# A change to a kernel

A Trainium2 kernel in Tile. Each change is traced through the code before it is run; then its result is given, and at the end why.

## The inputs

From the reference program:

~~~python
kernel_name = 'mk_adaln_attn_ffn_d2_seqx_r4_74af43'
~~~

The reference program's inputs, by name, type and shape:

~~~text
x: float32 [4, 512, 512]
fside_BxSxS_0: float32 [4, 512, 512]
cond_512: float32 [4, 128]
L0_cond_w: float32 [512]
L0_cond_u: float32 [512]
L0_attn_in_proj_w: float32 [2320, 512]
L0_attn_conv_w: float32 [1280, 4]
L0_attn_conv_b: float32 [1280]
L0_attn_dt_bias: float32 [16]
L0_attn_A_log: float32 [16]
L0_attn_D_skip: float32 [16]
L0_attn_norm_w: float32 [1024]
L0_attn_out_proj_w: float32 [512, 1024]
L0_cond2_w: float32 [512]
L0_cond2_u: float32 [512]
L0_ffn_gate_w: float32 [8, 512]
L0_ffn_gate_b: float32 [8]
L0_ffn_w1: float32 [8, 1024, 512]
L0_ffn_b1: float32 [8, 1024]
L0_ffn_w2: float32 [8, 512, 512]
L0_ffn_b2: float32 [8, 512]
L1_cond_w: float32 [512]
L1_cond_u: float32 [512]
L1_attn_w_q: float32 [512, 2048]
L1_attn_w_kv: float32 [512, 1024]
L1_attn_w_dense: float32 [2048, 512]
L1_cond2_w: float32 [512]
L1_cond2_u: float32 [512]
L1_ffn_gate_w: float32 [1408, 512]
L1_ffn_up_w: float32 [1408, 512]
L1_ffn_down_w: float32 [512, 1408]
L1_ffn_gate_s: float32 [1408]
L1_ffn_up_s: float32 [1408]
L1_ffn_down_s: float32 [512]
~~~

## The kernel

This version passes the check below. Parts that the changes do not touch are left out, as marked.

~~~python
from contextlib import ExitStack
import numpy as np
import concourse.bass as bass
import concourse.tile as tile
from concourse import mybir
from concourse.masks import make_identity
from concourse._compat import with_exitstack
F32 = mybir.dt.float32
F32R = mybir.dt.float32r
I32 = mybir.dt.int32
U32 = mybir.dt.uint32
AF = mybir.ActivationFunctionType
ALU = mybir.AluOpType
AX = mybir.AxisListType
PSUM = bass.MemoryType.PSUM
DRAM = bass.MemoryType.DRAM
P = 128
B, T, C = 4, 512, 512
NC = C // P
NT = T // P
# ... lines 21 to 26 left out
E, I = 8, 512
NI = I // P
CAP = B * T
BLK = 256
NBLK = 2 * B * T // BLK + E - 1
DUMP = E * CAP
ROWS_MOE = DUMP + BLK
W1W = NC * 2 * P
WEW = W1W + C
ALPHA = 1.702
HEADS, GROUPS, KVC = 16, 4, 128
HPG = HEADS // GROUPS
SCALE = KVC ** -0.5
MASKED = -1.0e30
INTER = 1408
NFF = INTER // P
RECIP_SCALE = -float(np.log(2.0)) / 2**23
RECIP_BIAS = float(np.log(2.0)) * (127.0 - 0.0430)
_COLS = [
# ... lines 46 to 51 left out
    ("b1", E * 2 * NI),
    ("gate_b", 1),
    ("gate_s", NFF),
    ("up_s", NFF),
# ... lines 56 to 71 left out
def block_kernel(ctx: ExitStack, tc: tile.TileContext, a: dict, out: bass.AP):
    nc = tc.nc
    const = ctx.enter_context(tc.tile_pool(name="const", bufs=1))
    dram = ctx.enter_context(tc.tile_pool(name="dram", bufs=1, space=DRAM))
    def banks(stack, name, **tags):
        assert sum(tags.values()) <= 8
        pool = stack.enter_context(
            tc.tile_pool(name=name, bufs=1, space=PSUM, reuse_waits="tile")
        )
        return lambda tag, name: pool.tile([P, 512], F32, tag=tag, name=name, bufs=tags[tag])
    def put_hi(eng, hi, src):
        if eng == "a":
            nc.scalar.copy(hi, src)
        elif eng == "v":
            nc.vector.tensor_copy(hi, src)
        else:
            nc.gpsimd.tensor_scalar(hi, src, 1.0, 1.0, ALU.mult, ALU.mult)
    def put_lo(eng, lo, src, hi):
        e = nc.vector if eng == "v" else nc.gpsimd
        e.tensor_tensor(lo, src, hi.bitcast(F32), ALU.subtract)
# ... lines 92 to 95 left out
    cols = const.tile([P, NCOLS], F32, name="cols")
    nc.sync.dma_start(out=cols, in_=a["cols"])
    rows = const.tile([P, NROWS], F32, name="rows")
    nc.scalar.dma_start(out=rows, in_=a["rows"].partition_broadcast(P))
    def col(name, i=0, n=1):
        lo = _COL[name][0] + i
        return cols[:, lo : lo + n]
# ... lines 103 to 105 left out
    ident = const.tile([P, P], F32, name="ident")
    make_identity(nc, ident)
    ones = const.tile([P, P], F32, name="ones")
    nc.gpsimd.memset(ones, 1.0)
    def triangle(name, op, step):
        t = const.tile([P, P], F32, name=name)
        nc.gpsimd.affine_select(out=t, in_=ones, compare_op=op, fill=0.0, base=0,
                                pattern=[[step, P]], channel_multiplier=-step)
        return t
# ... lines 115 to 137 stand in the diff
    decay = const.tile([P, 4 * NC, B], F32, name="decay")
    nc.vector.tensor_tensor(
        decay,
        ew.unsqueeze(2).to_broadcast([P, 4 * NC, B]),
        tf_dec.unsqueeze(1).to_broadcast([P, 4 * NC, B]),
        ALU.mult,
    )
    negA = const.tile([P, NH], F32, name="negA")
    nc.scalar.activation(negA, row("A_log"), AF.Exp)
    nc.vector.tensor_scalar(negA, negA, -1.0, None, ALU.mult)
    def scratch(name, shape):
        return dram.tile(shape, F32, name=name)
    x1d = [scratch(f"x1d_{b}", [P, NC, T]) for b in range(B)]
    gd = {(l, b): scratch(f"gd{l}_{b}", [P, NC, T]) for l in range(4) for b in range(B)}
    wxd = [scratch(f"wxd_{m}", [P, 2, NC, P]) for m in range(NCV)]
# ... lines 153 to 165 stand in the diff
    class Row:
        pass
    def gate_unit(ls, b, cc):
        n = len(ls)
        kt = wk.tile([P, T], F32, tag="kt", name="kt", bufs=2)
        nc.sync.dma_start(out=kt, in_=a["fT"][cc * P : (cc + 1) * P, b, :])
        def weights(name, u):
            e = wk.tile([P, 2, T], F32, tag=name, name=name)
            if u is None:
# ... lines 175 to 177 left out
            nc.scalar.activation(e[:, 0, :], e[:, 1, :], AF.Exp)
# ... lines 179 to 181 left out
        f = wk.tile([P, 2, 2, T], F32, tag="wf", name="wf")
        r = wk.tile([P, 2, T], F32, tag="wr", name="wr")
        for i, l in enumerate(ls):
            lc = l * NC + cc
            d1 = decay[:, lc, b : b + 1]
            db = d1.to_broadcast([P, T])
# ... lines 188 to 191 left out
            nc.vector.scalar_tensor_tensor(
                f[:, :, i, : T - 1], r[:, :, 1:], d1, f[:, :, i, : T - 1], ALU.mult, ALU.add
            )
            eu = weights("eu", col("wkv_u", lc))
# ... lines 196 to 198 left out
        nc.scalar.activation(
            q, den.bitcast(I32), AF.Exp, scale=RECIP_SCALE, bias=c_log[:, b : b + 1]
        )
        nc.gpsimd.tensor_tensor(den, den, q, ALU.mult)
        nc.gpsimd.tensor_tensor(num, num, q, ALU.mult)
        nc.scalar.activation(q, den, AF.Square, scale=c_inv[:, b : b + 1], bias=1.0)
        nc.scalar.activation(q, q, AF.Square, bias=0.5)
        nc.vector.scalar_tensor_tensor(
            num, den, c_two[:, b : b + 1], num, ALU.subtract, ALU.mult
        )
        for i, l in enumerate(ls):
# ... lines 210 to 219 stand in the diff
            if todo:
                gate_unit(*todo.pop(0))
    def load_gate(pool, l, b, cc, bufs=2):
        g = pool.tile([P, T], F32, tag="gl", name="gl", bufs=bufs)
        nc.sync.dma_start(out=g, in_=gd[l, b][:, cc, :])
        return g
    def gated(th, x, g):
# ... lines 227 to 240 stand in the diff
        bank = banks(ph, "ps_ssm", inp=2, seg=2, tp=2, acc=2)
        pump(NC)
        b1s = wp.tile([P, E, 2, NI], F32, name="b1s")
        b1v = col("b1", 0, E * 2 * NI).rearrange("p (e g j) -> p e g j", e=E, g=2)
# ... lines 245 to 252 stand in the diff
        nc.gpsimd.memset(before, 1.0)
# ... lines 254 to 260 stand in the diff
        wdt = wp.tile([P, 2, NC * NH], F32R, name="wdt")
        raw_split(wdt, a["wdt"], NC * NH, "a", "v")
        def conv_weights(b, m):
            w = wp.tile([P, 2, NC * P], F32R, tag="wx", name="wx", bufs=3)
            if b == 0:
                raw_split(w, a["wx"][m], NC * P, "a", "g")
                nc.sync.dma_start(out=wxd[m].rearrange("p a k c -> p a (k c)"), in_=w.bitcast(F32))
            else:
                nc.sync.dma_start(out=w.bitcast(F32), in_=wxd[m].rearrange("p a k c -> p a (k c)"))
            return w.rearrange("p a (k c) -> p a k c", c=P)
        def z_weights(b, j, t2):
            w = wp.tile([P, 2, NC * ZW], F32R, tag="wz", name="wz", bufs=2)
# ... lines 273 to 278 left out
        def out_weights(fresh, k2):
            w = wp.tile([P, 2, C], F32, tag="wo", name="wo", bufs=2)
            if fresh:
                nc.sync.dma_start(out=w, in_=a["wo"][:, k2 * 2 : k2 * 2 + 2, :])
                for k in range(2):
                    nc.scalar.activation(
                        w[:, k, :], w[:, k, :], AF.Copy, scale=col("norm_w", k2 * 2 + k)
# ... lines 286 to 290 left out
        def time_steps(h):
            w = wdt.rearrange("p a (k h) -> p a k h", h=NH)
            pt = bank("inp", "pt")
            for k in range(NC):
                mm3(pt[:NH, :], (w[:, 0, k, :], w[:, 1, k, :]), (h[:, 0, k, :], h[:, 1, k, :]),
                    k == 0, k == NC - 1)
            dtT = sm.tile([NH, T], F32, tag="rowsT", name="dtT")
            nc.scalar.copy(dtT, pt[:NH, :])
            pdt = bank("inp", "pdt")
            for t in range(NT):
                nc.tensor.transpose(
                    pdt[:, t * NH : (t + 1) * NH], dtT[:, t * P : (t + 1) * P], ident[:NH, :NH]
                )
            n = NT * NH
            def small(name):
                return sm.tile([P, n], F32, tag=name, name=name)
            v = small("dtv")
            nc.vector.tensor_tensor(
                v.rearrange("p (t h) -> p t h", h=NH),
                pdt[:, :n].rearrange("p (t h) -> p t h", h=NH),
                row("dt_bias").unsqueeze(1).to_broadcast([P, NT, NH]),
                ALU.add,
            )
            z = small("dtz")
            nc.vector.scalar_tensor_tensor(z, v, -1.0, v, ALU.mult, ALU.min)
            nc.scalar.activation(z, z, AF.Exp)
            w = small("dtw")
            nc.vector.tensor_scalar(w, z, 2.0, None, ALU.add)
            nc.vector.reciprocal(w, w)
            nc.vector.tensor_tensor(w, w, z, ALU.mult)
            w2 = small("dtw2")
            nc.vector.tensor_tensor(w2, w, w, ALU.mult)
            p = small("dtp")
# ... lines 324 to 333 left out
            nc.vector.tensor_tensor(
                dA, dt, negA.unsqueeze(1).to_broadcast([P, NT, NH]), ALU.mult
            )
            return dt, dA
        def conv_chunk(h, b, m):
            w = conv_weights(b, m)
            pc = bank("inp", "pc")
# ... lines 341 to 343 left out
            acc = sm.tile([P, T], F32, tag="cv", name="cv", bufs=2)
            nc.scalar.activation(
                acc, pc, AF.Identity, bias=col("conv_b", m), scale=col("conv_w", m * KC + KC - 1)
            )
            for s in range(1, KC):
                nc.vector.scalar_tensor_tensor(
                    acc[:, s:],
                    pc[:, : T - s],
                    col("conv_w", m * KC + KC - 1 - s),
# ... lines 353 to 357 left out
            res = sm.tile([P, T], F32, tag=tag, name=f"xc{m}", bufs=bufs)
            nc.scalar.activation(res, acc, AF.Silu)
            return res
        def z_gates(h, b, t2):
            zs = sm.tile([P, 2, DI], F32, tag="zs", name="zs", bufs=2)
            for j in range(NZ):
                w = z_weights(b, j, t2)
                pz = bank("inp", "pz").rearrange("p (t c) -> p t c", c=ZW)
                for i in range(2):
                    tok = slice((t2 * 2 + i) * P, (t2 * 2 + i + 1) * P)
                    for k in range(NC):
                        mm3(pz[:, i, :], (h[:, 0, k, tok], h[:, 1, k, tok]),
                            (w[:, 0, k, :], w[:, 1, k, :]), k == 0, k == NC - 1)
                nc.scalar.activation(zs[:, :, j * ZW : (j + 1) * ZW], pz, AF.Silu)
            return zs
        def heads(ap16, hh):
# ... lines 374 to 481 stand in the diff
                xg = sm.tile([P, T], F32, tag="xg", name="xg", bufs=2)
                nc.sync.dma_start(out=xg, in_=a["xT"][cc * P : (cc + 1) * P, b, :])
                hf = gated(xg, xg, load_gate(sm, 0, b, cc))
                put_hi("a", h[:, 0, cc, :], hf)
                put_lo("g", h[:, 1, cc, :], hf, h[:, 0, cc, :])
            v = Row()
            v.Bc = conv_chunk(h, b, NDI)
            v.Cc = conv_chunk(h, b, NDI + 1)
            v.dt, v.dA = time_steps(h)
# ... lines 491 to 496 left out
        def tile_in(v, t):
            tok = slice(t * P, (t + 1) * P)
            pe = bank("tp", "pe")
            for i, m in enumerate((tri_le, tri_gt, ones)):
# ... lines 501 to 504 left out
            nc.scalar.activation(v.ex.rearrange("p a h -> p (a h)"), pe[:, : 3 * NH], AF.Exp)
            pcb = bank("tp", "pcb")
            nc.tensor.matmul(pcb[:, :P], lhsT=v.Bc[:, tok], rhs=v.Cc[:, tok], start=True, stop=True)
            nc.tensor.transpose(pcb[:, P : 2 * P], v.Bc[:, tok], ident)
# ... lines 509 to 511 left out
            nc.scalar.copy(v.bt, pcb[:, P : 2 * P])
# ... lines 513 to 515 left out
            for hh in range(2):
                pxt = bank("tp", "pxt")
                for j in range(4):
                    nc.tensor.transpose(
                        pxt[:, j * P : (j + 1) * P], v.xc[hh * 4 + j][:, tok], ident
# ... lines 521 to 527 left out
                v.xdt.append(xdt)
                if t < NT - 1:
# ... lines 530 to 533 left out
                    v.xdd.append(xdd)
        def tile_half(v, t, hh):
            tok = slice(t * P, (t + 1) * P)
            first, last = t == 0, t == NT - 1
            ch = slice(hh * 512, (hh + 1) * 512)
            y, xdt = v.y[:, ch], v.xdt[hh]
            pyd = bank("acc", "pyd")
            for q in range(2):
                h0 = hh * 8 + q * 4
                r = sm.tile([P, 4, P], F32, tag="r", name="r", bufs=2)
                for i in range(4):
                    nc.scalar.activation(
                        r[:, i, :], tri_le, AF.Copy, scale=v.dA[:, t, h0 + i : h0 + i + 1]
# ... lines 547 to 556 left out
                for i in range(4):
                    hd = slice((q * 4 + i) * HD, (q * 4 + i + 1) * HD)
# ... lines 559 to 562 left out
            if not first:
                pyo = bank("acc", "pyo")
                nc.tensor.matmul(pyo, lhsT=v.Cc[:, tok], rhs=v.st[hh], start=True, stop=True)
# ... lines 566 to 568 left out
            if not last:
# ... lines 570 to 572 left out
                if first:
                    nc.scalar.copy(st, pst)
# ... lines 575 to 583 left out
        def tile_out(b, t, y, ss):
            tok = slice(t * P, (t + 1) * P)
# ... lines 586 to 592 left out
            for _ in range(3):
# ... lines 594 to 596 left out
            nc.scalar.activation(y, y, AF.Copy, scale=rs)
            yT = sm.tile([P, NDI, P], F32, tag="yT", name="yT")
            for hh in range(2):
                pyt = bank("tp", "pyt")
                for j in range(4):
                    c0 = (hh * 4 + j) * P
                    nc.tensor.transpose(pyt[:, j * P : (j + 1) * P], y[:, c0 : c0 + P], ident)
                nc.scalar.copy(
# ... lines 605 to 611 left out
                    nc.tensor.matmul(
                        po[:, m, :],
                        lhsT=wo[:, k % 2, m * P : (m + 1) * P],
                        rhs=yT[:, k, :],
                        start=(k == 0 and m == 0),
                        stop=(k == NDI - 1 and m == NC - 1),
                    )
            xs = sm.tile([P, NC, P], F32, tag="xs", name="xs")
# ... lines 620 to 625 stand in the diff
        next(parts)
        pump(2)
        done = None
        ahead = None
# ... lines 630 to 645 stand in the diff
                    ahead = next(parts)
            if b + 1 < B:
# ... lines 648 to 654 stand in the diff
        def small(name, shape):
            return sm.tile([P, *shape], F32, name=name)
        n_e = small("n_e", [E])
        nc.vector.tensor_tensor(n_e, base, first_row, ALU.subtract)
        steps = small("steps", [CAP // BLK])
        nc.gpsimd.iota(steps, pattern=[[BLK, CAP // BLK]], base=0, channel_multiplier=0,
                       allow_small_or_imprecise_dtypes=True)
        full = small("full", [E, CAP // BLK])
        nc.vector.tensor_tensor(
            full,
            n_e.unsqueeze(2).to_broadcast([P, E, CAP // BLK]),
            steps.unsqueeze(1).to_broadcast([P, E, CAP // BLK]),
            ALU.is_gt,
        )
        nb = small("nb", [E])
        nc.vector.tensor_reduce(nb, full, AX.X, ALU.add)
        upto = small("upto", [E, E])
        nc.gpsimd.memset(upto, 1.0)
        nc.gpsimd.affine_select(out=upto, in_=upto, compare_op=ALU.is_ge, fill=0.0, base=0,
                                pattern=[[1, E], [-1, E]], channel_multiplier=0)
        nc.vector.tensor_tensor(upto, upto, nb.unsqueeze(1).to_broadcast([P, E, E]), ALU.mult)
        cum = small("cum", [E])
        nc.vector.tensor_reduce(cum, upto, AX.X, ALU.add)
        ib = small("ib", [NBLK])
        nc.gpsimd.iota(ib, pattern=[[1, NBLK]], base=0, channel_multiplier=0,
                       allow_small_or_imprecise_dtypes=True)
        past = small("past", [NBLK, E])
        nc.vector.tensor_tensor(
            past,
            ib.unsqueeze(2).to_broadcast([P, NBLK, E]),
            cum.unsqueeze(1).to_broadcast([P, NBLK, E]),
            ALU.is_ge,
        )
        who = small("who", [2, NBLK])
        nc.vector.tensor_reduce(who[:, 0, :], past, AX.X, ALU.add)
        nc.vector.tensor_tensor(past, past, nb.unsqueeze(1).to_broadcast([P, NBLK, E]), ALU.mult)
        nc.vector.tensor_reduce(who[:, 1, :], past, AX.X, ALU.add)
        nc.vector.tensor_tensor(who[:, 1, :], ib, who[:, 1, :], ALU.subtract)
        nc.vector.tensor_scalar(who[:, 1, :], who[:, 1, :], float(BLK), None, ALU.mult)
        nc.vector.scalar_tensor_tensor(
            who[:, 1, :], who[:, 0, :], float(CAP), who[:, 1, :], ALU.mult, ALU.add
        )
        shift = small("shift", [E])
# ... lines 698 to 736 stand in the diff
                in_=b1d[bass.ds(e, 1)].rearrange("o p f -> p (o f)"),
            )
            b2 = sm.tile([P, C], F32, tag="b2", name="b2")
            nc.sync.dma_start(out=b2, in_=a["b2"][bass.ds(e, 1), :].to_broadcast([P, C]))
            hT = sm.tile([P, 2, NC, BLK], F32R, tag="hT", name="hT")
            for k2 in range(NC // 2):
                pt = bank("tp", "pht")
                for k in range(2):
                    for n in range(2):
                        c0 = (k2 * 2 + k) * P
                        nc.tensor.transpose(
                            pt[:, (k * 2 + n) * P : (k * 2 + n + 1) * P], hr[:, n, c0 : c0 + P], ident
                        )
                ptv = pt.rearrange("p (k t) -> p k t", t=BLK)
                ks = slice(k2 * 2, k2 * 2 + 2)
                put_hi("a", hT[:, 0, ks, :], ptv)
                put_lo("v", hT[:, 1, ks, :], ptv, hT[:, 0, ks, :])
            po = [bank("acc", "po") for _ in range(2)]
            for j in range(NI):
                raw = wp.tile([P, WEW], F32, tag="wraw", name="wraw", bufs=4)
                nc.sync.dma_start(
                    out=raw, in_=a["we"][bass.ds(e, 1), j].rearrange("o p f -> p (o f)")
# ... lines 759 to 765 stand in the diff
                for g in range(2):
                    for k in range(NC):
                        mm3(pg[:, g, :], (w1[:, 0, k, g, :], w1[:, 1, k, g, :]),
                            (hT[:, 0, k, :], hT[:, 1, k, :]), k == 0, k == NC - 1)
                sg = sm.tile([P, BLK], F32, tag="sg", name="sg")
                nc.scalar.activation(sg, pg[:, 0, :], AF.Silu, bias=b1[:, 0, j : j + 1], scale=ALPHA)
                nc.vector.scalar_tensor_tensor(
                    sg, pg[:, 1, :], b1[:, 1, j : j + 1], sg, ALU.add, ALU.mult
                )
                y = sm.tile([P, 2, BLK], F32R, tag="y", name="y", bufs=2)
                put_hi("g", y[:, 0, :], sg)
                put_lo("g", y[:, 1, :], sg, y[:, 0, :])
                for n in range(2):
                    ts = slice(n * P, (n + 1) * P)
                    mm3(po[n], (y[:, 0, ts], y[:, 1, ts]), (w2[:, 0, :], w2[:, 1, :]),
                        j == 0, j == NI - 1)
            ot = sm.tile([P, 2, C], F32, tag="ot", name="ot")
            for n in range(2):
                nc.vector.scalar_tensor_tensor(
                    ot[:, n, :], po[n], 1.0 / ALPHA, b2, ALU.mult, ALU.add
                )
            nc.sync.dma_start(
# ... lines 788 to 796 stand in the diff
        sm = ph.enter_context(tc.tile_pool(name="att", bufs=2, reuse_waits="tile"))
        mask = wa.tile([P, P], F32, name="mask", bufs=1)
        nc.gpsimd.memset(mask, 0.0)
        nc.gpsimd.affine_select(out=mask, in_=mask, compare_op=ALU.is_ge, fill=MASKED, base=0,
                                pattern=[[-1, P]], channel_multiplier=1)
# ... lines 802 to 808 stand in the diff
            nc.sync.dma_start(out=x, in_=x1d[b])
# ... lines 810 to 826 stand in the diff
                    nc.tensor.transpose(
                        pt[:, c * P : (c + 1) * P], ys[0][:, c * P : (c + 1) * P], ident
                    )
                xv = x[:, :, t * P : (t + 1) * P]
                nc.vector.tensor_tensor(xv, xv, pt.rearrange("p (c t) -> p c t", t=P), ALU.add)
            return x
        def gate(l, b, x):
            h = sm.tile([P, 2, NC, T], F32R, tag="h", name="h")
            for cc in range(NC):
                th = sm.tile([P, T], F32, tag="th", name="th")
                hf = gated(th, x[:, cc, :], load_gate(sm, l, b, cc))
                put_hi("a", h[:, 0, cc, :], hf)
                put_lo("v", h[:, 1, cc, :], hf, h[:, 0, cc, :])
            return h
        def keys_values(h, bank):
            kT = sm.tile([P, GROUPS, 2, T], F32R, tag="kT", name="kT", bufs=1)
            for g in range(GROUPS):
                w = weights("wk", g).rearrange("p a (k c) -> p a k c", c=KVC)
# ... lines 845 to 848 left out
                put_hi("a", kT[:, g, 0, :], pk)
                put_lo("v", kT[:, g, 1, :], pk, kT[:, g, 0, :])
            v = sm.tile([P, NT, 2, GROUPS * KVC], F32R, tag="v", name="v", bufs=1)
            w = [weights("wv", k) for k in range(NC)]
            for t in range(NT):
                tok = slice(t * P, (t + 1) * P)
                pv = bank("q", "pv")
                for k in range(NC):
                    mm3(pv, (h[:, 0, k, tok], h[:, 1, k, tok]), (w[k][:, 0, :], w[k][:, 1, :]),
                        k == 0, k == NC - 1)
                put_hi("a", v[:, t, 0, :], pv)
                put_lo("v", v[:, t, 1, :], pv, v[:, t, 0, :])
            return kT, v
        def attend(x, h, kT, v, bank, between):
            for g in range(GROUPS):
                ctxT, wds = [], []
                for i in range(HPG):
                    wq = weights("wq", g * HPG + i).rearrange("p a (k c) -> p a k c", c=KVC)
                    wds.append(weights("wd", g * HPG + i))
                    pq = bank("q", "pq")
                    for k in range(NC):
                        mm3(pq, (wq[:, 0, k, :], wq[:, 1, k, :]), (h[:, 0, k, :], h[:, 1, k, :]),
                            k == 0, k == NC - 1)
                    q = sm.tile([P, 2, T], F32R, tag="q", name="q")
                    nc.scalar.mul(q[:, 0, :], pq, SCALE)
                    nc.vector.scalar_tensor_tensor(
                        q[:, 1, :], pq, SCALE, q[:, 0, :].bitcast(F32), ALU.mult, ALU.subtract
                    )
                    pT = sm.tile([P, 2, NT * (NT + 1) // 2, P], F32R, tag="pT", name="pT")
                    for qi in range(NT):
                        n = (qi + 1) * P
                        qs = slice(qi * P, n)
# ... lines 881 to 885 left out
                        nc.vector.tensor_reduce(nmax, psc[:, :n], AX.X, ALU.max, negate=True)
                        pr = sm.tile([P, T], F32, tag="pr", name="pr", bufs=3)
                        rsum = sm.tile([P, 1], F32, tag="rsum", name="rsum", bufs=4)
                        nc.scalar.activation(
                            pr[:, :n], psc[:, :n], AF.Exp, bias=nmax, accum_out=rsum
# ... lines 891 to 898 left out
                        for j0, n, at, step in ((0, 2, qi, 3), (2, 2, qi + 5, 1)):
                            n = min(n, qi + 1 - j0)
                            if n > 0:
                                pv = ptp[:, j0 * P : (j0 + n) * P].rearrange("p (j q) -> p j q", q=P)
# ... lines 903 to 935 left out
                hf = sm.tile([P, T], F32, tag="th", name="hf")
# ... lines 937 to 946 left out
                ot = sm.tile([P, T], F32, tag="th", name="ot")
# ... lines 948 to 969 left out
def _lay_out(n):
# ... lines 971 to 977 left out
    w1, b1 = np.asarray(n["L0_ffn_w1"]), np.asarray(n["L0_ffn_b1"])
    w2 = np.asarray(n["L0_ffn_w2"])
    inp = np.asarray(n["L0_attn_in_proj_w"])
# ... lines 981 to 1003 left out
    wq = np.asarray(n["L1_attn_w_q"]).reshape(NC, P, HEADS, KVC).transpose(2, 1, 0, 3)
    wkv_ = np.asarray(n["L1_attn_w_kv"]).reshape(NC, P, 2, GROUPS, KVC)
    wd = np.asarray(n["L1_attn_w_dense"]).reshape(HEADS, P, C)
# ... lines 1007 to 1042 left out
~~~

## The check

Each version is built for the chip and then run in the instruction-level simulator with its race detector on. The run must end, and the outputs must be finite and agree with the reference within bounds. A version can fail by a data race, a semaphore race, a deadlock, NaN or inf, wrong values, a read of memory that it has not written, or a refusal by the build. The simulator fills memory that was never written with NaN and refuses most reads of bytes that still belong to an earlier tile. Tile gives a tile its slot at its first write; tiles of one tag take their slots in the order in which the code first writes them, while other ready work may be reordered; a deadlock over slots is found when the kernel is built.

## Change 1, to the kernel above

~~~diff
--- before.py
+++ after.py
@@ -115,23 +115,28 @@
     tri_le = triangle("tri_le", ALU.is_ge, 1)
     tri_lt = triangle("tri_lt", ALU.is_gt, 1)
     tri_gt = triangle("tri_gt", ALU.is_gt, -1)
-    tf = const.tile([P, B], F32, name="tf")
+    th = const.tile([P, B], F32, name="tf")
     with ExitStack() as ph:
         tf_ps = banks(ph, "ps_tf", tf=1)("tf", "tf_ps")
         nc.tensor.matmul(tf_ps[:, :B], lhsT=ones, rhs=col("condT", 0, B), start=True, stop=True)
-        nc.scalar.activation(tf, tf_ps[:, :B], AF.Sigmoid)
+        nc.scalar.activation(th, tf_ps[:, :B], AF.Tanh, scale=0.5)
     tf_dec = const.tile([P, B], F32, name="tf_dec")
-    nc.vector.tensor_scalar(tf_dec, tf, 0.5, 0.5, ALU.mult, ALU.add)
+    nc.vector.tensor_scalar(tf_dec, th, 0.25, 0.75, ALU.mult, ALU.add)
+    v = const.tile([P, B], F32, name="c_sq")
+    nc.vector.tensor_scalar(v, th, 0.05, 0.45, ALU.mult, ALU.add)
     c_log = const.tile([P, B], F32, name="c_log")
+    nc.vector.tensor_scalar(c_log, v, 1.115, RECIP_BIAS - 0.9026, ALU.mult, ALU.add)
+    c_inv = const.tile([P, B], F32, name="c_inv")
     c_two = const.tile([P, B], F32, name="c_two")
-    c_inv = const.tile([P, B], F32, name="c_inv")
-    nc.vector.tensor_scalar(c_two, tf, 0.1, 0.4, ALU.mult, ALU.add)
-    nc.scalar.activation(c_log, c_two, AF.Ln)
-    nc.vector.tensor_scalar(c_log, c_log, 0.5, RECIP_BIAS, ALU.mult, ALU.add)
-    nc.scalar.activation(c_two, c_two, AF.Sqrt)
-    nc.vector.reciprocal(c_inv, c_two)
+    c = const.tile([P, B], F32, name="c_one")
+    nc.vector.tensor_scalar(c, v, 0.746, 0.3355, ALU.mult, ALU.add)
+    for _ in range(3):
+        nc.vector.reciprocal(c_inv, c)
+        nc.vector.tensor_tensor(c_inv, c_inv, v, ALU.mult)
+        nc.vector.tensor_tensor(c_two, c, c_inv, ALU.add)
+        nc.vector.tensor_scalar(c, c_two, 0.5, None, ALU.mult)
+    nc.vector.reciprocal(c_inv, c)
     nc.vector.tensor_scalar(c_inv, c_inv, -1.0, None, ALU.mult)
-    nc.vector.tensor_scalar(c_two, c_two, 2.0, None, ALU.mult)
     ew = const.tile([P, 4 * NC], F32, name="ew")
     nc.scalar.activation(ew, col("wkv_w", 0, 4 * NC), AF.Exp)
     nc.scalar.activation(ew, ew, AF.Exp, scale=-1.0)
@@ -153,13 +158,10 @@
     wzd = [scratch(f"wzd_{j}", [P, 2, NC, ZW]) for j in range(NZ)]
     wod = [scratch(f"wod_{k}", [P, 2, C]) for k in range(NDI // 2)]
     b1d = scratch("b1d", [E, P, 2 * NI])
-    hsd = scratch("hsd", [ROWS_MOE, C])
+    hsd = scratch("hsd", [B * T, C])
+    tokd = dram.tile([ROWS_MOE, 1], U32, name="tokd")
     ysd = scratch("ysd", [NBLK * BLK, C])
     late = {}
-    for name, n in (("wk", GROUPS), ("wv", NC), ("wq", HEADS), ("wd", HEADS),
-                    ("fg", NFF), ("fu", NFF), ("fd", NFF)):
-        for i in range(n):
-            late[name, i] = scratch(f"{name}d_{i}", [P, 2, 512])
     keep = ctx.enter_context(tc.tile_pool(name="moe_keep", bufs=1, reuse_waits="tile"))
     early = ctx.enter_context(ExitStack())
     wk = early.enter_context(tc.tile_pool(name="wkv", bufs=1, reuse_waits="tile"))
@@ -210,10 +212,8 @@
             g = wk.tile([P, T], F32, tag="g", name="g", bufs=2)
             nc.vector.scalar_tensor_tensor(g, r[:, i, :], 0.75, f[:, 1, i, :], ALU.add, ALU.mult)
             nc.sync.dma_start(out=gd[l, b][:, cc, :], in_=g)
-    todo = [((0,), 0, cc) for cc in range(NC)]
-    todo += [((0, 1), 1, cc) for cc in range(NC)]
-    todo += [((1,), 0, cc) for cc in range(NC)]
-    todo += [((0, 1), b, cc) for b in range(2, B) for cc in range(NC)]
+    todo = [((l,), 0, cc) for l in range(2) for cc in range(NC)]
+    todo += [((0, 1), b, cc) for b in range(1, B) for cc in range(NC)]
     todo += [((2, 3), b, cc) for b in range(B) for cc in range(NC)]
     def pump(n=1):
         for _ in range(n):
@@ -227,14 +227,14 @@
         nc.scalar.activation(th, x, AF.Tanh, scale=-0.5)
         nc.vector.scalar_tensor_tensor(th, th, 1.0, g, ALU.subtract, ALU.mult)
         return th
-    gates12 = []
-    picks = keep.tile([P, B, 2, NT, E], F32, name="picks")
-    rows_of = keep.tile([P, B, 2, NT], F32, name="rows_of")
-    slots = keep.tile([P, B, 2 * NT], U32, name="slots")
-    base = keep.tile([P, E], F32, name="base0")
-    nc.gpsimd.iota(base, pattern=[[CAP, E]], base=0, channel_multiplier=0,
+    picks = keep.tile([P, B, NT, 2, E], F32, name="picks")
+    w12 = keep.tile([P, B, NT, 2], F32, name="w12")
+    rows_of = keep.tile([P, B, NT, 2], F32, name="rows_of")
+    slots = keep.tile([P, B, NT, 2], U32, name="slots")
+    first_row = keep.tile([P, E], F32, name="first_row")
+    nc.gpsimd.iota(first_row, pattern=[[CAP, E]], base=0, channel_multiplier=0,
                    allow_small_or_imprecise_dtypes=True)
-    first_row = base
+    base = first_row
     with ExitStack() as ph:
         wp = ph.enter_context(tc.tile_pool(name="ssm_w", bufs=1, reuse_waits="tile"))
         sm = ph.enter_context(tc.tile_pool(name="ssm", bufs=1, reuse_waits="tile"))
@@ -245,8 +245,11 @@
         nc.vector.tensor_scalar(b1s[:, :, 0, :], b1v[:, :, 0, :], ALPHA, None, ALU.mult)
         nc.vector.tensor_scalar(b1s[:, :, 1, :], b1v[:, :, 1, :], 1.0, None, ALU.add)
         nc.sync.dma_start(out=b1d.rearrange("e p f -> p e f"), in_=b1s.rearrange("p e g j -> p e (g j)"))
-        zero = wp.tile([P, P], F32, name="zero")
-        nc.gpsimd.memset(zero, 0.0)
+        zero = wp.tile([P, ROWS_MOE // P], U32, name="zero")
+        nc.gpsimd.memset(zero, 0)
+        nc.sync.dma_start(out=tokd.rearrange("(p n) o -> p (n o)", p=P), in_=zero)
+        tid = wp.tile([P, B * NT], U32, name="tid")
+        nc.gpsimd.iota(tid, pattern=[[P, B * NT]], base=0, channel_multiplier=1)
         gw = wp.tile([P, NC, E], F32, name="gw")
         nc.sync.dma_start(out=gw, in_=a["gate_wT"])
         before = wp.tile([P, E, E], F32, name="before")
@@ -254,7 +257,7 @@
         nc.gpsimd.affine_select(out=before, in_=before, compare_op=ALU.is_gt, fill=0.0, base=0,
                                 pattern=[[1, E], [-1, E]], channel_multiplier=0)
         def raw_split(hl, src, n, eng_hi, eng_lo):
-            raw = sm.tile([P, n], F32, tag="hr", name="raw", bufs=2)
+            raw = sm.tile([P, n], F32, tag="raw", name="raw", bufs=1)
             nc.sync.dma_start(out=raw, in_=src)
             put_hi(eng_hi, hl[:, 0, :], raw)
             put_lo(eng_lo, hl[:, 1, :], raw, hl[:, 0, :])
@@ -374,108 +377,79 @@
             return ap16[:, hh * 8 : (hh + 1) * 8].unsqueeze(2).to_broadcast([P, 8, HD])
         def split(ap512):
             return ap512.rearrange("p (h d) -> p h d", d=HD)
-        def route(b, base):
-            hr = [sm.tile([P, 2, C], F32, tag="hr", name="hr", bufs=2) for _ in range(NT // 2)]
+        def route(b, t, xs):
+            nonlocal base
+            tok = slice(t * P, (t + 1) * P)
+            gl = sm.tile([P, NC, P], F32, tag="gt1", name="gt1")
+            nc.sync.dma_start(out=gl, in_=gd[1, b][:, :, tok])
+            h1 = sm.tile([P, NC, P], F32, tag="h1", name="h1")
+            gated(h1, xs, gl)
             pl = bank("inp", "pl")
             for cc in range(NC):
-                xg = sm.tile([P, T], F32, tag="xg", name="xg", bufs=2)
-                nc.sync.dma_start(out=xg, in_=x1d[b][:, cc, :])
-                h1 = gated(xg, xg, load_gate(sm, 1, b, cc))
                 nc.tensor.matmul(
-                    pl[:E, :], lhsT=gw[:, cc, :], rhs=h1, start=(cc == 0), stop=(cc == NC - 1)
-                )
-                pt = bank("inp", "pht")
-                for t in range(NT):
-                    nc.tensor.transpose(
-                        pt[:, t * P : (t + 1) * P], h1[:, t * P : (t + 1) * P], ident
-                    )
-                for i in range(NT // 2):
-                    nc.scalar.copy(
-                        hr[i][:, :, cc * P : (cc + 1) * P],
-                        pt[:, i * 2 * P : (i + 1) * 2 * P].rearrange("p (t c) -> p t c", c=P),
-                    )
+                    pl[:E, :P], lhsT=gw[:, cc, :], rhs=h1[:, cc, :], start=(cc == 0), stop=(cc == NC - 1)
+                )
+            lgT = sm.tile([E, P], F32, tag="lgT", name="lgT")
+            nc.scalar.activation(lgT, pl[:E, :P], AF.Identity, bias=col("gate_b")[:E])
+            pt = bank("inp", "pht")
+            for cc in range(NC):
+                nc.tensor.transpose(pt[:, cc * P : (cc + 1) * P], h1[:, cc, :], ident)
+            hr = sm.tile([P, C], F32, tag="hr", name="hr")
+            nc.scalar.copy(hr, pt)
+            n = b * NT + t
+            nc.sync.dma_start(out=hsd[n * P : (n + 1) * P, :], in_=hr)
             def small(name, shape, dt=F32):
                 return sm.tile([P, *shape], dt, tag=name, name=name)
-            lgT = sm.tile([E, T], F32, tag="rowsT", name="lgT")
-            nc.scalar.activation(lgT, pl[:E, :], AF.Identity, bias=col("gate_b")[:E])
             pr = bank("inp", "prt")
-            for t in range(NT):
-                nc.tensor.transpose(
-                    pr[:, t * E : (t + 1) * E], lgT[:, t * P : (t + 1) * P], ident[:E, :E]
-                )
-            lg = small("lg", [NT, E])
-            nc.vector.tensor_copy(lg.rearrange("p t e -> p (t e)"), pr[:, : NT * E])
-            l_e = lg.unsqueeze(3).to_broadcast([P, NT, E, E])
-            l_j = lg.unsqueeze(2).to_broadcast([P, NT, E, E])
-            gt = small("gt", [NT, E, E])
+            nc.tensor.transpose(pr[:, :E], lgT, ident[:E, :E])
+            lg = small("lg", [E])
+            nc.vector.tensor_copy(lg, pr[:, :E])
+            l_e = lg.unsqueeze(2).to_broadcast([P, E, E])
+            l_j = lg.unsqueeze(1).to_broadcast([P, E, E])
+            gt = small("gt", [E, E])
             nc.vector.tensor_tensor(gt, l_j, l_e, ALU.is_gt)
-            eq = small("eq", [NT, E, E])
+            eq = small("eq", [E, E])
             nc.vector.tensor_tensor(eq, l_j, l_e, ALU.is_equal)
-            nc.vector.tensor_tensor(
-                eq, eq, before.unsqueeze(1).to_broadcast([P, NT, E, E]), ALU.mult
-            )
+            nc.vector.tensor_tensor(eq, eq, before, ALU.mult)
             nc.vector.tensor_tensor(gt, gt, eq, ALU.add)
-            rank = small("rank", [NT, E])
+            rank = small("rank", [E])
             nc.vector.tensor_reduce(rank, gt, AX.X, ALU.add)
-            is1, is2 = picks[:, b, 0], picks[:, b, 1]
+            is1, is2 = picks[:, b, t, 0, :], picks[:, b, t, 1, :]
             nc.vector.tensor_scalar(is1, rank, 0.0, None, ALU.is_equal)
             nc.vector.tensor_scalar(is2, rank, 1.0, None, ALU.is_equal)
-            sel = small("sel", [NT, E])
+            sel = small("sel", [E])
             nc.vector.tensor_tensor(sel, is1, is2, ALU.add)
             pp = bank("inp", "pp")
-            n = NT * E
-            sf = sel.rearrange("p t e -> p (t e)")
-            nc.tensor.matmul(pp[:, :n], lhsT=tri_lt, rhs=sf, start=True, stop=True)
-            nc.tensor.matmul(pp[:, n : 2 * n], lhsT=ones, rhs=sf, start=True, stop=True)
-            upto = small("upto", [NT + 1, E])
-            nc.vector.tensor_copy(upto[:, 0, :], base)
-            for t in range(NT):
-                nc.vector.tensor_tensor(
-                    upto[:, t + 1, :], upto[:, t, :], pp[:, n + t * E : n + (t + 1) * E], ALU.add
-                )
-            pos = small("pos", [NT, E])
+            nc.tensor.matmul(pp[:, :E], lhsT=tri_lt, rhs=sel, start=True, stop=True)
+            nc.tensor.matmul(pp[:, E : 2 * E], lhsT=ones, rhs=sel, start=True, stop=True)
+            pos = small("pos", [E])
+            nc.vector.tensor_tensor(pos, pp[:, :E], base, ALU.add)
+            after = keep.tile([P, E], F32, tag="base", name="base", bufs=2)
+            nc.vector.tensor_tensor(after, base, pp[:, E : 2 * E], ALU.add)
+            base = after
+            w = small("slw", [2, E])
             nc.vector.tensor_tensor(
-                pos, pp[:, :n].rearrange("p (t e) -> p t e", e=E), upto[:, :NT, :], ALU.add
+                w, picks[:, b, t], pos.unsqueeze(1).to_broadcast([P, 2, E]), ALU.mult
             )
-            after = keep.tile([P, E], F32, name=f"base{b + 1}")
-            nc.vector.tensor_copy(after, upto[:, NT, :])
-            sl = rows_of[:, b]
-            for i, m in enumerate((is1, is2)):
-                w = small("slw", [NT, E])
-                nc.vector.tensor_tensor(w, m, pos, ALU.mult)
-                nc.vector.tensor_reduce(sl[:, i, :], w, AX.X, ALU.add)
-            slot = sm.tile([P, 2 * NT], U32, tag="slot", name="slot", bufs=2)
-            nc.vector.tensor_copy(slot, sl.rearrange("p i t -> p (i t)"))
-            for t in range(NT):
-                for i in range(2):
-                    n = i * NT + t
-                    nc.gpsimd.indirect_dma_start(
-                        out=hsd, in_=hr[t // 2][:, t % 2, :], in_offset=None,
-                        out_offset=bass.IndirectOffsetOnAxis(ap=slot[:, n : n + 1], axis=0),
-                    )
-            v1 = small("v1", [NT])
-            nc.vector.tensor_reduce(v1, lg, AX.X, ALU.max)
+            sl = rows_of[:, b, t, :]
+            nc.vector.tensor_reduce(sl, w, AX.X, ALU.add)
+            slot = sm.tile([P, 2], U32, tag="slot", name="slot", bufs=2)
+            nc.vector.tensor_copy(slot, sl)
+            for i in range(2):
+                nc.gpsimd.indirect_dma_start(
+                    out=tokd, in_=tid[:, n : n + 1], in_offset=None,
+                    out_offset=bass.IndirectOffsetOnAxis(ap=slot[:, i : i + 1], axis=0),
+                )
+            v = small("v", [2])
+            nc.vector.tensor_reduce(v[:, 0:1], lg, AX.X, ALU.max)
             nc.vector.tensor_tensor(lg, lg, is2, ALU.mult)
-            v2 = small("v2", [NT])
-            nc.vector.tensor_reduce(v2, lg, AX.X, ALU.add)
-            nc.vector.tensor_tensor(v2, v2, v1, ALU.subtract)
-            nc.scalar.activation(v2, v2, AF.Exp)
-            nc.vector.tensor_scalar(v1, v2, 1.0, None, ALU.add)
-            w12 = keep.tile([P, 2, NT], F32, name=f"w12_{b}")
-            nc.vector.reciprocal(w12[:, 0, :], v1)
-            nc.vector.tensor_tensor(w12[:, 1, :], v2, w12[:, 0, :], ALU.mult)
-            gates12.append(w12)
-            return after
-        zfill = ROWS_MOE // P
-        def fill(n):
-            nonlocal zfill
-            n = min(n, zfill)
-            if n:
-                zfill -= n
-                nc.sync.dma_start(
-                    out=hsd[zfill * P : (zfill + n) * P, :].rearrange("(p n) (k c) -> p (n k) c", p=P, c=P),
-                    in_=zero.unsqueeze(1).to_broadcast([P, n * NC, P]),
-                )
+            nc.vector.tensor_reduce(v[:, 1:2], lg, AX.X, ALU.add)
+            nc.vector.tensor_tensor(v[:, 1:2], v[:, 1:2], v[:, 0:1], ALU.subtract)
+            nc.scalar.activation(v[:, 1:2], v[:, 1:2], AF.Exp)
+            nc.vector.tensor_scalar(v[:, 0:1], v[:, 1:2], 1.0, None, ALU.add)
+            w1 = w12[:, b, t, 0:1]
+            nc.vector.reciprocal(w1, v[:, 0:1])
+            nc.vector.tensor_tensor(w12[:, b, t, 1:2], v[:, 1:2], w1, ALU.mult)
         def project(b):
             h = sm.tile([P, 2, NC, T], F32R, tag="h", name="h")
             for cc in range(NC):
@@ -620,6 +594,7 @@
             nc.sync.dma_start(out=xs, in_=a["xT"][:, b, tok].rearrange("(c p) t -> p c t", p=P))
             nc.vector.tensor_tensor(xs, xs, po, ALU.add)
             nc.sync.dma_start(out=x1d[b][:, :, tok], in_=xs)
+            route(b, t, xs)
         parts = project(0)
         v = next(parts)
         pump(2)
@@ -630,16 +605,12 @@
         for b in range(B):
             v.st = [None, None]
             for t in range(NT):
-                if b == 0:
-                    fill(33)
                 tile_in(v, t)
                 tile_half(v, t, 0)
                 tile_half(v, t, 1)
                 if done:
                     tile_out(*done)
                 done = (b, t, v.y, v.ss)
-                if t == 1 and b > 0:
-                    base = route(b - 1, base)
                 pump(2 if b == 0 else 1)
                 if t == 2 and b + 1 < B:
                     parts = project(b + 1)
@@ -648,7 +619,6 @@
                 next(parts)
                 v = ahead
         tile_out(*done)
-        base = route(B - 1, base)
     tab = keep.tile([P, 2, NBLK], I32, name="tab")
     with ExitStack() as ph:
         sm = ph.enter_context(tc.tile_pool(name="tab", bufs=1, reuse_waits="tile"))
@@ -698,39 +668,33 @@
         nc.vector.tensor_tensor(shift, cum, nb, ALU.subtract)
         nc.vector.tensor_scalar(shift, shift, float(BLK), None, ALU.mult)
         nc.vector.tensor_tensor(shift, shift, first_row, ALU.subtract)
-        pv = picks.rearrange("p b i t e -> p (b i t) e")
-        rv = rows_of.rearrange("p b i t -> p (b i t)")
+        pv = picks.rearrange("p b t i e -> p (b t i) e")
+        rv = rows_of.rearrange("p b t i -> p (b t i)")
         nc.vector.tensor_tensor(
             pv, pv, shift.unsqueeze(1).to_broadcast([P, B * 2 * NT, E]), ALU.mult
         )
         add = small("add", [B * 2 * NT])
         nc.vector.tensor_reduce(add, pv, AX.X, ALU.add)
-        nc.vector.tensor_tensor(slots.rearrange("p b n -> p (b n)"), rv, add, ALU.add)
+        nc.vector.tensor_tensor(slots.rearrange("p b t i -> p (b t i)"), rv, add, ALU.add)
         nc.vector.tensor_scalar(tab[:, 1, :], who[:, 1, :], float(DUMP), None, ALU.min)
         nc.vector.tensor_scalar(tab[:, 0, :], who[:, 0, :], float(E - 1), None, ALU.min)
     with ExitStack() as ph:
         wp = ph.enter_context(tc.tile_pool(name="moe_w", bufs=1, reuse_waits="tile"))
         sm = ph.enter_context(tc.tile_pool(name="moe", bufs=2, reuse_waits="tile"))
         bank = banks(ph, "ps_moe", tp=2, gl=2, acc=4)
-        prep = []
-        prep += [(a[name][i], dst) for (name, i), dst in late.items()]
-        def prepare(n):
-            for _ in range(n):
-                if prep:
-                    src, dst = prep.pop(0)
-                    raw = wp.tile([P, 512], F32, tag="praw", name="praw", bufs=2)
-                    nc.sync.dma_start(out=raw, in_=src)
-                    hl = wp.tile([P, 2, 512], F32R, tag="phl", name="phl", bufs=2)
-                    put_hi("a", hl[:, 0, :], raw)
-                    put_lo("g", hl[:, 1, :], raw, hl[:, 0, :])
-                    nc.sync.dma_start(out=dst, in_=hl.bitcast(F32))
         for i in range(NBLK):
             e = nc.sync.value_load(tab[0:1, 0, i : i + 1], min_val=0, max_val=E - 1)
             r0 = nc.sync.value_load(tab[0:1, 1, i : i + 1], min_val=0, max_val=DUMP)
+            tok = sm.tile([P, 2], U32, tag="tok", name="tok")
+            nc.sync.dma_start(
+                out=tok, in_=tokd[bass.ds(r0, BLK), :].rearrange("(n p) o -> p (n o)", p=P)
+            )
             hr = sm.tile([P, 2, C], F32, tag="hr", name="hr")
-            nc.sync.dma_start(
-                out=hr, in_=hsd[bass.ds(r0, BLK), :].rearrange("(n p) c -> p n c", p=P)
-            )
+            for n in range(2):
+                nc.gpsimd.indirect_dma_start(
+                    out=hr[:, n, :], out_offset=None, in_=hsd,
+                    in_offset=bass.IndirectOffsetOnAxis(ap=tok[:, n : n + 1], axis=0),
+                )
             b1 = sm.tile([P, 2, NI], F32, tag="b1", name="b1")
             nc.sync.dma_start(
                 out=b1.rearrange("p g j -> p (g j)"),
@@ -759,7 +723,7 @@
                 )
                 w = wp.tile([P, 2, WEW], F32R, tag="whl", name="whl", bufs=5)
                 put_hi("a", w[:, 0, :], raw)
-                put_lo("v", w[:, 1, :], raw, w[:, 0, :])
+                put_lo("g" if j == NI - 1 else "v", w[:, 1, :], raw, w[:, 0, :])
                 w1 = w[:, :, :W1W].rearrange("p a (k g c) -> p a k g c", k=NC, g=2)
                 w2 = w[:, :, W1W:]
                 pg = bank("gl", "pg").rearrange("p (g t) -> p g t", t=BLK)
@@ -788,9 +752,7 @@
                 out=ysd[i * BLK : (i + 1) * BLK, :].rearrange("(n p) c -> p n c", p=P), in_=ot
             )
             pump(1)
-            prepare(4)
         pump(len(todo))
-        prepare(len(prep))
     early.close()
     with ExitStack() as ph:
         wa = ph.enter_context(tc.tile_pool(name="att_w", bufs=2, reuse_waits="tile"))
@@ -802,7 +764,15 @@
         def weights(name, i):
             tag, bufs = ("wd", HPG + 1) if name == "wd" else ("w4", 6)
             w = wa.tile([P, 2, 512], F32R, tag=tag, name=name, bufs=bufs)
-            nc.sync.dma_start(out=w.bitcast(F32), in_=late[name, i])
+            if (name, i) in late:
+                nc.sync.dma_start(out=w.bitcast(F32), in_=late[name, i])
+            else:
+                late[name, i] = scratch(f"{name}d_{i}", [P, 2, 512])
+                raw = wa.tile([P, 512], F32, tag="raw", name="raw", bufs=3)
+                nc.sync.dma_start(out=raw, in_=a[name][i])
+                put_hi("a", w[:, 0, :], raw)
+                put_lo("g", w[:, 1, :], raw, w[:, 0, :])
+                nc.sync.dma_start(out=late[name, i], in_=w.bitcast(F32))
             return w
         def combine(b, bank):
             x = sm.tile([P, NC, T], F32, tag="x", name="x")
@@ -810,17 +780,16 @@
             for t in range(NT):
                 ys = []
                 for i in range(2):
-                    n = i * NT + t
                     y = sm.tile([P, C], F32, tag=f"yg{i}", name=f"yg{i}")
                     nc.gpsimd.indirect_dma_start(
                         out=y, out_offset=None, in_=ysd,
-                        in_offset=bass.IndirectOffsetOnAxis(ap=slots[:, b, n : n + 1], axis=0),
+                        in_offset=bass.IndirectOffsetOnAxis(ap=slots[:, b, t, i : i + 1], axis=0),
                     )
                     ys.append(y)
-                w = gates12[b]
-                nc.scalar.activation(ys[0], ys[0], AF.Copy, scale=w[:, 0, t : t + 1])
+                w = w12[:, b, t, :]
+                nc.scalar.activation(ys[0], ys[0], AF.Copy, scale=w[:, 0:1])
                 nc.vector.scalar_tensor_tensor(
-                    ys[0], ys[1], w[:, 1, t : t + 1], ys[0], ALU.mult, ALU.add
+                    ys[0], ys[1], w[:, 1:2], ys[0], ALU.mult, ALU.add
                 )
                 pt = bank("tp", "pyt")
                 for c in range(NC):
~~~

### Trace

**Step 1. The hunks in order.**
- Constants: `tf` (sigmoid) becomes `th` (tanh of half); `tf_dec`, `c_log`, `c_two`, `c_inv` are rebuilt; new const tiles `c_sq`, `c_one`.
- DRAM: `hsd` shrinks to `[B * T, C]`; new `tokd` `[ROWS_MOE, 1]` U32; the `late` scratch loop goes.
- `todo`: order of gate units.
- `keep`: `picks`, `rows_of`, `slots` become (b, t, i); `w12` is one tile; `first_row` replaces `base0`.
- `zero` is U32 and fills `tokd`; new `tid`; `raw_split` uses tag `raw`, bufs 1.
- `route` runs per 128 tokens, called from `tile_out`; `fill` is removed.
- Table phase: layout strings.
- MoE: `tok` load, two gathers into `hr`; `prepare` removed; one `put_lo` moves to GpSimd.
- Attention: `weights` splits on first use and stores to `late`; `combine` re-indexed.

**Step 2. Are the constants the same numbers?**
sigmoid(x) = 0.5 + 0.5 tanh(x/2). So 0.5·tf + 0.5 = 0.25·th + 0.75, and 0.1·tf + 0.4 = 0.05·th + 0.45; both match the new lines, and v lies in [0.4, 0.5].

`c` starts at 0.746v + 0.3355, which at v = 0.45 is 0.6712 against a root of 0.6708. Each trip sets `c_inv` = v/c, `c_two` = c + v/c, `c` = half. After three trips `c` is the root to fp32, `c_two` is 2c, and the closing reciprocal and negation give -1/c. All three are exact enough.

**Step 3. Does the linear `c_log` harm anything?**
It replaces 0.5·ln v by 1.115v − 0.9026. At 0.40: −0.4566 against −0.4581. At 0.45: −0.4009 against −0.3993. At 0.50: −0.3451 against −0.3466. The error is about 0.0016.

It only sets the guess q in `gate_unit`. With d = 1 − den·q/c, the lines build (d²+0.5)² + 0.75 = 1 + d² + d⁴, times −c(1+d), so the relative remainder is d⁶. A guess a few percent off gives about 1e-8, so 0.0016 disappears.

**Step 4. Are the gates in DRAM before `route` reads them?**
`route(b, t, xs)` reads `gd[1, b][:, :, tok]`, earlier than the old per-batch call did. Would it read scratch that no emitted instruction has written?

- `pump(NC)` emits the four ((0,), 0, cc). The two `pump(2)` calls around `next(parts)` emit the four ((1,), 0, cc). That is 8 before the loop.
- b=0, t=0: `done` is None, so no route; `pump(2)`. At t=1 the first `route(0, 0)` finds `gd[1, 0]` complete.
- `pump(2)` runs before `project(1)` at t=2, so 6 more units are out; the first four are ((0,1), 1, cc), and `gd[0, 1]` is complete.
- End of b=0: 16 units, covering b=2. In b=1, `pump(1)` four times covers b=3. `project(2)` and `project(3)` and their routes follow those writes.

The old list needed the other order; the new list fits the new schedule.

**Step 5. `route`, first, middle and last trip.**
`xs` is [P, 4, 128] after the `po` add, the bytes sent to `x1d`. `gated(h1, xs, gl)` has three equal shapes. `pl[:E, :P]` accumulates over cc 0..3 with start at 0. `lgT` reads `pl`; `pt` takes four transposes; `hr` copies 512 columns.

The `inp` tag has two banks: pl, pht, prt, pp. `prt` needs one of the two banks free, and `lgT` has read `pl` by then in program order; `pp` needs one too, and `hr` has read `pht`. Program order itself is a valid schedule, so no slot cycle appears.

In `pp`, two matmuls with start=True share a bank. The Trainium skill's PSUM page says that `first_mm` clears bits and not data; neither column set accumulates further, so columns 0..7 survive. The vector ops each take one PSUM input.

**Step 6. Is `base` alive when used?**
`nonlocal base` binds the name of `block_kernel`, assigned before `route` is defined. Trip 0 reads `first_row` and writes `after` in slot 0; trip 1 slot 1; trip 2 slot 0 again, after trip 1 read it for `pos` and `after`. Trip 15 leaves the last tile, which `n_e` reads; nothing takes tag `base` later. `first_row` is never overwritten.

**Step 7. Ranks, picks, weights.**
`gt[e, j]` compares lg[j] with lg[e], and `before` holds e > j, so ties go as they did. `w` is [P, 2, E] reduced into `rows_of[:, b, t, :]`, [P, 2]. `v` holds the maximum and then the second minus the maximum; 1/(1+exp) and its product go to `w12`. `lg` is overwritten only after `gt` and `eq` have read it. `combine` reads the same b, t, i.

**Step 8. Do the token ids name the right rows?**
`tid[p, n]` = 128n + p, and `hsd[n * P ...]` stores token 128n + p. ROWS_MOE = 16384 + 256 = 16640 = 128·130, the width of `zero`, so every `tokd` row is written. The scatter puts `tid` at `slot`; slots within one DMA are distinct, since `tri_lt` counts earlier tokens strictly and the experts have separate CAP ranges.

MoE block i: `tok[p, n]` = `tokd[r0 + 128n + p]`, and `hr[:, n, :]` gathers those rows. For r0 = DUMP the rows are 16384..16639, all zero, giving token 0: finite and in range. Padding output in `ysd` is never addressed by `slots`.

**Step 9. Order of the fills, scatters and gathers.**
The DMA page warns that two DMAs on the same engines are not ordered without a completion wait. All these touch the tracked DRAM tiles `tokd` and `hsd`, and Tile adds the semaphores from access history: fill, then scatters, then the load with `ds(r0, BLK)`, then the gathers. `r0` is loaded on sync and used on sync. The [P, 2] read has a non-contiguous last dimension; the same page says this becomes one descriptor per element, 256 here, which is slow and legal.

**Step 10. Operands and attention weights.**
The unsigned `iota` into `tid` has integer values up to 2047; the Trainium skill does not say that U32 is barred. GpSimd `put_lo` reads only SBUF (`raw`, `w`), so the no-PSUM rule holds.

In `weights`, the first use writes `raw` by DMA, then hi, lo, then the store to a new scratch; later uses load it. The `late` key is set before the store, and any reload depends on it through the tile. `raw` has three buffers, each released by hi and lo. The unseen FFN lines might use `late` directly; that cannot be read here.

**Step 11. Space.**
In the SSM phase, tag `hr` had 2 × 4 KiB; now `raw`, `hr`, `gt1`, `h1` are about 4+2+2+2 KiB, less about 2 KiB saved in the small route tiles. Growth is under 1 KiB. Attention grows by 6 KiB in `raw`; its total cannot be formed from the printed lines. MoE loses `praw` and `phl`.

**Step 12. Weighing.**
No printed line yields a fault. The riskiest new access is the early read of `gd[1, b]` in `route`, closed by the new `todo` list with 8 units pumped before the loop. What remains is attention space and the builder's view of 4-byte indirect rows and U32 `iota`. The forecast is a pass.

Verdict before the run: it passes the check (chance of passing: 77 in 100).

### Result

The version passed the check.

## Why change 1 passed

A near version produced NaN or inf:

~~~text
NonfiniteError: gd1_0_125 has 32768 nan elements, 50%
~~~

From that version to this one (the hunks that bear on the fault; 10 others are left out):

~~~diff
--- before.py
+++ after.py
@@ -216,8 +213,6 @@
             nc.vector.scalar_tensor_tensor(g, r[:, i, :], 0.75, f[:, 1, i, :], ALU.add, ALU.mult)
             nc.sync.dma_start(out=gd[l, b][:, cc, :], in_=g)
-    todo = [((0,), 0, cc) for cc in range(NC)]
-    todo += [((0, 1), 1, cc) for cc in range(NC)]
-    todo += [((1,), 0, cc) for cc in range(NC)]
-    todo += [((0, 1), b, cc) for b in range(2, B) for cc in range(NC)]
+    todo = [((l,), 0, cc) for l in range(2) for cc in range(NC)]
+    todo += [((0, 1), b, cc) for b in range(1, B) for cc in range(NC)]
     todo += [((2, 3), b, cc) for b in range(B) for cc in range(NC)]
     def pump(n=1):
~~~

The riskiest point is the new early read in `route`: `nc.sync.dma_start(out=gl, in_=gd[1, b][:, :, tok])`, reached from `tile_out` at b=0, t=1. All four cc of `gd[1, 0]` must have been emitted by then.

`pump(NC)`, two `pump(2)` calls before the loop and `pump(2)` at t=0 emit 4+2+2+2 = 10 units. `todo = [((l,), 0, cc) for l in range(2) for cc in range(NC)]` makes units 5 to 8 write layer 1, batch 0, so they are out in time.

In the near version `((0, 1), 1, cc)` came second and `((1,), 0, cc)` third, so units 9 and 10 wrote only cc 0 and 1. The read takes 128·4·128 = 65536 elements; two unwritten cc are 32768, exactly the message's 50% on `gd1_0_125`. A read traced before its writer gets no dependency on it, so the DRAM scratch still holds NaN. That fill rule comes from the check's text.

The old list also stands in the kernel before the change. There `route(b - 1, base)` first ran at b=1, t=1, after 8+8+1 = 17 units.

On a chip. No chip run of this version is shown, and a pass in the simulator leaves that open.

The trace in hindsight. The forecast was right. Step 4 decided it: eight units before the loop, route first at t=1, `gd[1, 0]` complete. The near version's 50% confirms that count.

Step 4 also says "The old list needed the other order". That is false: with the new order 14 units are out before `project(1)`, and units 9 to 12 write batch 1, so the old schedule would be served too (not run).

The pass settles for this build and simulator the doubts left in step 12: attention space, 4-byte indirect rows and the U32 `iota`. Step 10's FFN use of `late` rested on left-out lines and did no harm. Step 11's attention total was never formed.

To carry over. When a consumer moves earlier beside a hand-ordered list of producer units, count the units emitted before its first call and check that they include every slice it reads.
